# A change to a kernel

A Trainium2 kernel in raw Bass. Each change is traced through the code before it is run; then its result is given, and at the end why.

## The inputs

From the reference program:

~~~python
kernel_name = 'mk_xattn_seq_d1_seqx_r4_33b51e'
~~~

The reference program's inputs, by name, type and shape:

~~~text
x: float32 [8, 512, 512]
ctx_2048: float32 [8, 1601, 512]
L0_xattn_ln1_w: float32 [512]
L0_xattn_ln1_b: float32 [512]
L0_xattn_ln2_w: float32 [512]
L0_xattn_ln2_b: float32 [512]
L0_xattn_maa_x: float32 [512]
L0_xattn_maa_w: float32 [512]
L0_xattn_maa_k: float32 [512]
L0_xattn_maa_v: float32 [512]
L0_xattn_maa_r: float32 [512]
L0_xattn_maa_g: float32 [512]
L0_xattn_maa_w1: float32 [512, 160]
L0_xattn_maa_w2: float32 [5, 32, 512]
L0_xattn_time_decay: float32 [512]
L0_xattn_decay_w1: float32 [512, 64]
L0_xattn_decay_w2: float32 [64, 512]
L0_xattn_faaaa: float32 [32, 16, 1]
L0_xattn_Wr: float32 [512, 512]
L0_xattn_Wk: float32 [512, 512]
L0_xattn_Wv: float32 [512, 512]
L0_xattn_Wg: float32 [512, 512]
L0_xattn_Wo: float32 [512, 512]
L0_xattn_gn_w: float32 [512]
L0_xattn_gn_b: float32 [512]
L0_xattn_fmaa_k: float32 [512]
L0_xattn_fmaa_r: float32 [512]
L0_xattn_fWk: float32 [512, 512]
L0_xattn_fWr: float32 [512, 512]
L0_xattn_fWv: float32 [512, 512]
~~~

## The kernel

This version passes the check below. Parts that the changes do not touch are left out, as marked.

~~~python
from contextlib import ExitStack
import numpy as np
import concourse.bass as bass
from concourse import mybir
F32 = mybir.dt.float32
BF16 = mybir.dt.bfloat16
ALU = mybir.AluOpType
ACT = mybir.ActivationFunctionType
P = 128
BATCH, T, C = 8, 512, 512
HEAD = 16
EPS = 1e-5
G = C // P
TILES = T // P
HG = P // HEAD
J4 = 4
SLOTS = HEAD // 2
LORA = 32
DECAY = 64
KINDS = ("w", "k", "v", "r", "g")
# ... lines 21 to 35 stand in the diff
        self.read = [None, None]
    def take(self, read_sem=None, value=None, per_row=None):
        at = self.n % 2
        self.n += 1
        free, self.read[at] = self.read[at], (read_sem, value, per_row)
# ... lines 41 to 52 left out
def wait(eng, sem, value):
    if isinstance(value, int) and value <= 0:
        return
    eng.wait_ge(sem, value)
def rows_done(b, ahead):
    return min(b + ahead + 1, BATCH) if isinstance(b, int) else b + ahead + 1
def build(nc, dram, out):
    with ExitStack() as ctx:
        def sb(name, shape, dt=F32):
            return ctx.enter_context(nc.sbuf_tensor(name, shape, dt))
# ... lines 63 to 66 left out
        W = {n: sb(f"W_{n}", [P, G, C]) for n in BIG}
        small = {n: sb(f"c_{n}", dram[n].shape, dram[n].dtype) for n in SMALL}
        vecs = small["vecs"]
# ... lines 70 to 72 left out
        def vec(name, c):
            return vecs[:, VECS.index(name), c:c + 1]
        bufA = sb("bufA", [P, TILES, C])
        bufB = sb("bufB", [P, G, T + 1])
        bufD = sb("bufD", [P, G, T])
        x1 = sb("x1", [P, TILES, C])
        mixed = {k: sb(f"mixed_{k}", [P, G, T]) for k in "kvrg"}
# ... lines 80 to 95 stand in the diff
        yg = sb("yg", [P, G, T])
        ps_bc = [psum("ps_bc0"), psum("ps_bc1")]
# ... lines 98 to 100 left out
        big_in = {n: sem(f"{n}_in") for n in BIG}
        small_in, x_in, res_in, out_stored = sem("small_in"), sem("x_in"), sem("res_in"), sem("out_stored")
        stack_in = [sem("stack_in0"), sem("stack_in1")]
        consts_set = sem("consts_set")
# ... lines 105 to 112 stand in the diff
        gsd_set, grs_set, yn_set, z_set, yg_set = map(sem, ("gsd_set", "grs_set", "yn_set", "z_set", "yg_set"))
        ln_stats, ln_aggr, ln_sd, ln_rs, ln_norm, ln_out, ln_edge = (
            {n: sem(f"ln{n}_{name}") for n in (1, 2)}
            for name in ("stats", "aggr", "sd", "rs", "norm", "out", "edge"))
        sx_set, xxx_set, t_set, mul_set, mix_set, td_set = map(
            sem, ("sx_set", "xxx_set", "t_set", "mul_set", "mix_set", "td_set"))
# ... lines 119 to 124 stand in the diff
            return STACK * (2 * b + g // 2 + 1)
        block = ctx.enter_context(nc.Block())
# ... lines 127 to 172 left out
        def _(pe):
# ... lines 174 to 179 left out
            def product(dst, lhs, rhs):
                for c in range(G):
                    last = nc.tensor.matmul(dst, lhs(c), rhs(c), start=(c == 0), stop=(c == G - 1))
                return last
            def transposes(n, b):
                pe.wait_ge(ln_norm[n], TILES * (b + 1))
                for c in range(G):
                    dst = bank_of(a_banks, ln_out[n], G * b + c + 1, G)
                    for t in range(TILES):
                        last = nc.tensor.transpose(dst[:, P * t:P * t + P], bufA[:, t, P * c:P * c + P],
                                                   small["ident"][:])
                    last.then_inc(a_full, 1)
            def low_rank(b):
                pe.wait_ge(xxx_set, G * (b + 1))
# ... lines 194 to 208 stand in the diff
            def decay(b):
                pe.wait_ge(mix_set, MULS * b + G)
                for h in range(2):
                    dst = bank_of(a_banks, td_set, 2 * b + h + 1, 2)
                    product(dst[0:DECAY, 0:T // 2], lambda c: small["dec1"][:, c, :],
                            lambda c: bufA[:, c, T // 2 * h:T // 2 * (h + 1)]).then_inc(a_full, 1)
# ... lines 215 to 225 stand in the diff
                    last = product(dst[:, :], lambda c: w[:, c, cols], lambda c: mixed[kind][:, c, :])
                last.then_inc(a_full, 1)
            def broadcast(b, g, j):
                wait(pe, kv_set, (G * b + g) * HEAD + j - 1)
                nc.tensor.matmul(ps_bc[j % 2][:, :], small["sel_v"][:, j % J4, :],
                                 v_stack[:, g % 2, j // J4, :], start=True, stop=True).then_inc(bc_full, 1)
            def reduce(b, g, i):
                s = G * b + g
                pe.wait_ge(rs_set, SLOTS * s + i + 1)
                if i == 0:
                    wait(pe, y_set, s)
                for e in range(2):
# ... lines 238 to 244 stand in the diff
                wait(pe, gsd_set, s)
                nc.tensor.matmul(ps_f[:, :], small["ones"][:], diag[:, :], start=True, stop=True).then_inc(diag_full, 1)
            def centre(s):
                pe.wait_ge(y_set, s + 1)
                nc.tensor.matmul(ps_f[:, :], small["center"][:], fin_y[:, :], start=True, stop=True).then_inc(cen_full, 1)
            def variance(s):
                pe.wait_ge(sq_set, s + 1)
                nc.tensor.matmul(ps_f[:, :], small["avg"][:], fin_s[:, :], start=True, stop=True).then_inc(var_full, 1)
            def out_proj(b, t):
                dst = bank_of(d_banks, x1_set, TILES * b + t + 1, TILES)
                pe.wait_ge(yg_set, G * (b + 1))
                product(dst[:, :], lambda c: yg[:, c, P * t:P * t + P], lambda c: W["Wo"][:, c, :]).then_inc(d_full, 1)
            def receptance(b, t):
                dst = bank_of(a_banks, rth_set, TILES * b + t + 1, TILES)
                pe.wait_ge(xr_set, G * (b + 1))
                product(dst[:, :], lambda c: bufD[:, c, P * t:P * t + P], lambda c: W["fWr"][:, c, :]).then_inc(a_full, 1)
            def key(b, f):
                dst = bank_of(a_banks, relu_set, G * b + f + 1, G)
                pe.wait_ge(xk_set, G * (b + 1))
                product(dst[:, :], lambda c: W["fWk"][:, c, P * f:P * f + P], lambda c: bufA[:, c, :]).then_inc(a_full, 1)
            def value(b, t):
                dst = bank_of(d_banks, rk_set, TILES * b + t + 1, TILES)
# ... lines 267 to 333 stand in the diff
            with pe.Fori(1, BATCH - 1) as b:
                a_banks.enter(b)
# ... lines 336 to 354 left out
        def _(act):
            banks = Banks(ps_a, ACT_JOBS)
            def job():
                src, number, _ = banks.take()
                act.wait_ge(a_full, number)
                return src
            def norm_sd(n, b):
                act.wait_ge(ln_aggr[n], TILES * (b + 1))
                nc.scalar.activation(sd[n][:, :], mv[n][:, :, 1], ACT.Sqrt, bias=eps[:, :]).then_inc(ln_sd[n], 1)
            def norm_out(n, b):
# ... lines 365 to 369 left out
                for c in range(G):
                    src = job()
                    nc.scalar.activation(bufB[:, c, 1:T + 1], src[:, :], ACT.Identity, bias=vec(f"ln{n}_b", c),
                                         scale=vec(f"ln{n}_w", c)).then_inc(ln_out[n], 1)
# ... lines 374 to 384 stand in the diff
                src = job()
                if kind == "v":
                    wait(act, dv_set, s - 1)
                    nc.scalar.activation(pv[:, par, :], src[:, :], ACT.Copy).then_inc(v_set, 1)
# ... lines 389 to 396 left out
                elif kind == "k":
                    wait(act, kv_set, HEAD * (s - 1))
                    wait(act, diag_set, s - 1)
                    nc.scalar.activation(pk[:, par, :], src[:, :], ACT.Copy).then_inc(k_set, 1)
                elif kind == "r":
                    wait(act, rs_set, SLOTS * (s - 1))
# ... lines 403 to 418 stand in the diff
            def centred(s):
                act.wait_ge(cen_full, s + 1)
                nc.scalar.activation(fin_y[:, :], ps_f[:, :], ACT.Copy).then_inc(yc_set, 1)
                wait(act, yn_set, s)
                nc.scalar.activation(fin_s[:, :], ps_f[:, :], ACT.Square).then_inc(sq_set, 1)
            def group_sd(s):
                act.wait_ge(var_full, s + 1)
                nc.scalar.activation(fin_s[:, :], ps_f[:, :], ACT.Sqrt, bias=eps[:, :]).then_inc(gsd_set, 1)
            def group_affine(s, g):
                act.wait_ge(yn_set, s + 1)
                nc.scalar.activation(fin_y[:, :], fin_y[:, :], ACT.Identity, bias=half_gn[:, 1, g:g + 1],
                                     scale=half_gn[:, 0, g:g + 1]).then_inc(z_set, 1)
            def receptance(b, t):
                nc.scalar.activation(bufB[:, t, 0:T], job()[:, :], ACT.Tanh, scale=0.5).then_inc(rth_set, 1)
                act.wait_ge(rth_set, TILES * b + t + 1)
                nc.scalar.activation(bufB[:, t, 0:T], bufB[:, t, 0:T], ACT.Identity, bias=half[:, :],
                                     scale=0.5).then_inc(rr_set, 1)
            def key(b, f):
# ... lines 437 to 490 stand in the diff
                row(b, True, True)
            banks.leave()
            last = BATCH - 1
            row(last, True, False)
# ... lines 495 to 504 left out
        def _(dve):
            banks = Banks(ps_d, DVE_JOBS)
            def job():
                src, number, _ = banks.take()
# ... lines 509 to 518 stand in the diff
                    nc.vector.tensor_tensor(two[:, e, 1:T + 1], ps_bc[e][:, :], pk[:, par, :], ALU.mult)\
                        .then_inc(kv_set, 1)
                if i == 0:
                    dve.wait_ge(w_set, s + 1)
# ... lines 523 to 538 left out
            def sum_y(s):
                dve.wait_ge(red_done, SLOTS * (s + 1))
                dve.wait_ge(dv_set, s + 1)
                wait(dve, yg_set, s)
                nc.vector.tensor_tensor(fin_y[:, :], ps_y[:, :], diag[:, :], ALU.add).then_inc(y_set, 1)
            def group_rs(s):
                dve.wait_ge(gsd_set, s + 1)
# ... lines 546 to 553 stand in the diff
                dve.wait_ge(ln_stats[n], TILES * (b + 1))
                nc.vector.memset(wait_carrier[:, :], 0.0)
                for t in range(TILES):
                    nc.vector.bn_aggr(mv[n][:, t, :], stats[n][:, t, :]).then_inc(ln_aggr[n], 1)
            def norm(n, src, b):
# ... lines 559 to 562 left out
                    dve.wait_ge(td_set, 2 * rows_done(b, 1))
                for t in range(TILES):
# ... lines 565 to 571 stand in the diff
                                                   ALU.mult, ALU.add).then_inc(xxx_set, 1)
            def mixes(b, kind):
                if kind == "w":
                    dve.wait_ge(ln_out[1], G * (b + 1))
# ... lines 576 to 583 left out
            def residual(b, t):
                if t == 0:
                    dve.wait_ge(res_in, 16 * (b + 1))
                src = job()
# ... lines 588 to 602 stand in the diff
            def value(b, t):
                dve.wait_ge(rr_set, TILES * b + t + 1)
# ... lines 605 to 651 stand in the diff
            n = VECS.index("gn_w")
            nc.vector.tensor_scalar(half_gn[:, :, :], vecs[:, n:n + 2, :], 0.5, None, ALU.mult).then_inc(consts_set, 1)
            dve.wait_ge(x_in, 16)
            for t in range(TILES):
                norm_stats(1, bufA, 0, t)
# ... lines 657 to 665 stand in the diff
                row(b, True, True)
            banks.leave()
            last = BATCH - 1
            row(last, True, False)
# ... lines 670 to 680 left out
        def _(pool):
            def read_out(b, g, i):
                s = G * b + g
# ... lines 684 to 697 stand in the diff
                pool.wait_ge(grs_set, s + 1)
                nc.gpsimd.tensor_tensor(fin_y[:, :], fin_y[:, :], fin_s[:, :], ALU.mult).then_inc(yn_set, 1)
            def gated_y(b, g):
                s = G * b + g
                pool.wait_ge(z_set, s + 1)
# ... lines 703 to 709 stand in the diff
                    wait(pool, sum_set, TILES * (b - 1))
                else:
                    pool.wait_ge(mix_set, MULS * rows_done(b, 1))
                nc.gpsimd.tensor_copy(bufB[:, :, 0], small["states"][:, b, n - 1, :]).then_inc(ln_edge[n], 1)
            def shift(n, b, done):
# ... lines 715 to 720 left out
                for c in range(G):
                    pool.wait_ge(ln_out[n], G * b + c + 1)
                    nc.gpsimd.tensor_tensor(bufD[:, c, :], bufB[:, c, 0:T], bufB[:, c, 1:T + 1], ALU.subtract)\
                        .then_inc(done, 1)
            def mixes(b, kind):
                for c in range(G):
# ... lines 727 to 774 stand in the diff
            last = BATCH - 1
            row(last, True, False)
            normalise_y(G * BATCH - 1)
# ... lines 778 to 785 stand in the diff
    import ml_dtypes
    import concourse.bacc as bacc
    from concourse.bass_utils import run_bass_kernel_spmd
    a = {k.replace("L0_xattn_", ""): np.asarray(v) for k, v in inputs.items()}
# ... lines 790 to 797 left out
    eye, row, col = np.eye(P, dtype=np.float32), np.arange(P)[:, None], np.arange(P)[None, :]
    same_head = (row % HG == col % HG).astype(np.float32)
    arrays = {
        "x": a["x"],
# ... lines 802 to 810 stand in the diff
        "sel_r": np.stack([(np.arange(32)[None, :] == HG * jj + row // HEAD) for jj in range(J4)], axis=1)
        .astype(np.float32),
        "ones": (row // HEAD == col % HG).astype(np.float32),
        "avg": same_head / HEAD,
# ... lines 815 to 823 left out
    dram = {n: nc.dram_tensor(f"in_{n}", v.shape, mybir.dt.from_np(v.dtype), kind="ExternalInput").ap()
# ... lines 825 to 829 left out
~~~

## The check

Each version is built for the chip and then run in the instruction-level simulator with its race detector on. The run must end, and the outputs must be finite and agree with the reference within bounds. A version can fail by a data race, a semaphore race, a deadlock, NaN or inf, wrong values, a read of memory that it has not written, or a refusal by the build. The simulator fills memory that was never written with NaN and refuses most reads of bytes that still belong to an earlier tile.

## Change 1, to the kernel above

~~~diff
--- before.py
+++ after.py
@@ -21,15 +21,33 @@
 VECS = ("ln1_w", "ln1_b", "ln2_w", "ln2_b", "maa_x", "maa_w", "maa_k", "maa_v", "maa_r", "maa_g",
         "time_decay", "faaaa", "gn_w", "gn_b", "fmaa_k", "fmaa_r")
 BIG = ("Wv", "Wk", "Wr", "Wg", "Wo", "fWr", "fWk", "fWv")
-SMALL = ("vecs", "lora1", "lora2", "lora2g", "dec1", "dec2", "ident", "sel_v", "sel_r", "ones",
+SMALL = ("vecs", "lora1", "lora2", "dec1", "second", "ident", "sel_v", "sel_r", "ones",
          "avg", "center", "states", "s0")
 MIX_ORDER = ("w", "v", "k", "r", "g")
 MULS = len(KINDS) * G
 STACK = 3 * J4 * 16
 ACT_JOBS = 5 * G + 2 * G + 2 + 2 + TILES + G
 DVE_JOBS = MULS + 2 * TILES
-PROJECT_AT = {"v": 0, "k": 1, "w": 2, "r": 3, "g": 4}
-PROJECT_LAST = {"v": 4, "k": 5, "w": 6, "r": 7, "g": 7}
+PROJECTIONS = {
+    0: [(0, 1, "v")], 1: [(0, 1, "k")], 2: [(0, 1, "w")], 3: [(0, 1, "r")],
+    8: [(0, 2, "v"), (0, 0, "g")], 9: [(0, 2, "k")], 10: [(0, 2, "w"), (0, 2, "r")], 11: [(0, 1, "g")],
+    17: [(0, 3, "v")], 18: [(0, 3, "k")], 19: [(0, 3, "w"), (0, 2, "g")], 20: [(0, 3, "r")], 21: [(0, 3, "g")],
+    26: [(1, 0, "v")], 28: [(1, 0, "k")], 29: [(1, 0, "w")], 30: [(1, 0, "r")],
+}
+MIX_AT = {0: "g", 23: "w", 24: "v", 25: "k", 27: "r"}
+OUT_AT = {6: (0, 1), 7: (2, 3)}
+RECEPTANCE_AT = {12: (0, 1), 13: (2, 3)}
+KEY_AT = {14: (0, 1), 15: (2, 3)}
+VALUE_AT = {16: (0, 1), 17: (2,), 18: (3,)}
+TOTAL_AT = {17: (0, 1), 18: (2,), 19: (3,)}
+LN2_NORM, LN2_TRANSPOSE, LN2_SHIFT, CHANNEL_MIX = 8, 9, 10, 11
+LN1_STATS, LN1_NORM, LN1_TRANSPOSE, LN1_SHIFT, LOW_RANK_IN, LOW_RANK, DECAY_AT = 17, 18, 19, 20, 21, 22, 25
+STATE_BUF = [i % 3 for i in range(SLOTS)]
+STATE_AGO = [2, 2, 5] + [3] * (SLOTS - 3)
+GATE_BUF = [0, 1, 2, 0]
+GATE_AGO = [1, 4, 4, 3]
+def projections(b, slot, more):
+    return [(b + ahead, g, kind) for ahead, g, kind in PROJECTIONS.get(slot, ()) if more or not ahead]
 class Banks:
     def __init__(self, banks, jobs_per_row):
         self.banks, self.jobs, self.n, self.loop = banks, jobs_per_row, 0, 0
@@ -80,16 +98,16 @@
         mixed["w"] = bufA
         xxx = mixed["g"]
         t4 = sb("t4", [P, T])
-        tg = sb("tg", [LORA, T])
-        td = sb("td", [DECAY, T])
+        tanhs = sb("tanhs", [DECAY + LORA, T])
+        td, tg = tanhs[0:DECAY, :], tanhs[DECAY:DECAY + LORA, :]
         stats, mv, sd = ({n: sb(f"{name}{n}", shape) for n in (1, 2)} for name, shape in
                          (("stats", [P, TILES, 6]), ("mv", [P, TILES, 2]), ("sd", [P, TILES])))
-        pk, pr, pv, pw, gate = (sb(n, [P, 2, T]) for n in ("pk", "pr", "pv", "pw", "gate"))
-        act_tmp = sb("act_tmp", [P, T])
+        pk, pr, pv, pw = (sb(n, [P, 2, T]) for n in ("pk", "pr", "pv", "pw"))
+        gate = sb("gate", [P, 3, T])
         v_hi, v_mid, v_lo = (sb(n, [P, T], BF16) for n in ("v_hi", "v_mid", "v_lo"))
         v_rest = sb("v_rest", [P, T])
         v_stack = sb("v_stack", [3 * 32, 2, J4, T], BF16)
-        state = sb("state", [P, 2, 2, T + 1])
+        state = sb("state", [P, 3, 2, T + 1])
         diag = sb("diag", [P, T])
         fin_y = sb("fin_y", [P, T])
         fin_s = sb("fin_s", [P, T])
@@ -105,8 +123,8 @@
         a_full, d_full = sem("a_full"), sem("d_full")
         bc_full, kv_set, s0_set, scan_set, rs_set, red_done = map(
             sem, ("bc_full", "kv_set", "s0_set", "scan_set", "rs_set", "red_done"))
-        k_set, r_set, v_set, e_set, w_set, gp_set, th_set, gate_set = map(
-            sem, ("k_set", "r_set", "v_set", "e_set", "w_set", "gp_set", "th_set", "gate_set"))
+        k_set, r_set, v_set, e_set, w_set, th_set, gate_set = map(
+            sem, ("k_set", "r_set", "v_set", "e_set", "w_set", "th_set", "gate_set"))
         vhi_set, vrest_set, vmid_set, vlo_set = map(sem, ("vhi_set", "vrest_set", "vmid_set", "vlo_set"))
         diag_set, diag_full, dv_set, y_set, cen_full, yc_set, sq_set, var_full = map(
             sem, ("diag_set", "diag_full", "dv_set", "y_set", "cen_full", "yc_set", "sq_set", "var_full"))
@@ -119,6 +137,7 @@
         x1_set, sxc_set, xk_set, xr_set, rth_set, rr_set, relu_set, kk_set, rk_set, sum_set = map(
             sem, ("x1_set", "sxc_set", "xk_set", "xr_set", "rth_set", "rr_set", "relu_set", "kk_set", "rk_set",
                   "sum_set"))
+        gate_bank = {}
         x_rows = dram["x"].rearrange("b (n p) c -> b p n c", p=P)
         out_rows = out.rearrange("b (n p) c -> b p n c", p=P)
         def stack_loaded(b, g):
@@ -194,15 +213,16 @@
                 dst = bank_of(a_banks, t_set, 2 * b + 1, 2)
                 product(dst[:, :], lambda c: small["lora1"][:, c, 0:P], lambda c: xxx[:, c, :]).then_inc(a_full, 1)
                 dst = bank_of(a_banks, t_set, 2 * b + 2, 2)
-                product(dst[0:LORA, :], lambda c: small["lora1"][:, c, P:P + LORA],
+                product(dst[DECAY:DECAY + LORA, :], lambda c: small["lora1"][:, c, P:P + LORA],
                         lambda c: xxx[:, c, :]).then_inc(a_full, 1)
-            def mixes(b, kind):
+            def mixes(b, kind, chunks):
                 f = KINDS.index(kind)
-                pe.wait_ge(t_set, 2 * (b + 1))
-                for c in range(G):
+                if chunks[0] == 0:
+                    pe.wait_ge(t_set, 2 * (b + 1))
+                for c in chunks:
                     dst = bank_of(d_banks, mul_set, MULS * b + G * MIX_ORDER.index(kind) + c + 1, MULS)
                     if kind == "g":
-                        lhs, rhs = small["lora2g"][:, P * c:P * c + P], tg[:, :]
+                        lhs, rhs = small["second"][DECAY:DECAY + LORA, P * c:P * c + P], tg
                     else:
                         lhs, rhs = small["lora2"][LORA * f:LORA * f + LORA, P * c:P * c + P], t4[LORA * f:LORA * f + LORA, :]
                     nc.tensor.matmul(dst[:, :], lhs, rhs, start=True, stop=True).then_inc(d_full, 1)
@@ -215,11 +235,13 @@
             def project(b, g, kind):
                 s = G * b + g
                 cols = slice(P * g, P * g + P)
-                read_sem = {"v": vhi_set, "k": k_set, "w": e_set, "r": r_set, "g": th_set}[kind]
+                read_sem = {"v": vhi_set, "k": k_set, "w": e_set, "r": r_set, "g": gate_set}[kind]
                 dst = bank_of(a_banks, read_sem, s + 1, G)
+                if kind == "g":
+                    assert gate_bank.setdefault(g, dst) is dst
                 if kind == "w":
                     pe.wait_ge(td_set, 2 * (b + 1))
-                    last = nc.tensor.matmul(dst[:, :], small["dec2"][:, cols], td[:, :], start=True, stop=True)
+                    last = nc.tensor.matmul(dst[:, :], small["second"][0:DECAY, cols], td, start=True, stop=True)
                 else:
                     pe.wait_ge(mix_set, MULS * b + G * (MIX_ORDER.index(kind) + 1))
                     w = W["W" + kind]
@@ -238,7 +260,7 @@
                     j = 2 * i + e
                     q = j // J4
                     last = nc.tensor.matmul(ps_y[32 * q:32 * q + 32, :], small["sel_r"][:, j % J4, :],
-                                            state[:, i % 2, e, 0:T], start=(j % J4 == 0), stop=(j % J4 == J4 - 1))
+                                            state[:, STATE_BUF[i], e, 0:T], start=(j % J4 == 0), stop=(j % J4 == J4 - 1))
                 last.then_inc(red_done, 1)
             def diagonal(s):
                 pe.wait_ge(diag_set, s + 1)
@@ -267,67 +289,67 @@
                 pe.wait_ge(kk_set, G * (b + 1))
                 product(dst[:, :], lambda c: bufD[:, c, P * t:P * t + P], lambda c: W["fWv"][:, c, :]).then_inc(d_full, 1)
             def row(b, prev, more):
-                for g in range(G):
+                for slot in range(G * SLOTS):
+                    g, i = divmod(slot, SLOTS)
                     s = G * b + g
-                    for i in range(SLOTS):
-                        if i == 0:
-                            pe.wait_ge(stack_in[g % 2], stack_loaded(b, g))
-                        broadcast(b, g, 2 * i)
-                        broadcast(b, g, 2 * i + 1)
-                        if i > 0:
-                            reduce(b, g, i - 1)
-                        elif g > 0:
-                            reduce(b, g - 1, SLOTS - 1)
-                        elif prev:
-                            reduce(b - 1, G - 1, SLOTS - 1)
-                        if (g > 0 or prev) and i == 1:
-                            centre(s - 1)
-                        if g < G - 1:
-                            for kind in [k for k, at in PROJECT_AT.items() if at == i]:
-                                project(b, g + 1, kind)
-                        elif more:
-                            for kind in [k for k, at in PROJECT_LAST.items() if at == i]:
-                                project(b + 1, 0, kind)
-                        if (g > 0 or prev) and i == 2:
-                            variance(s - 1)
-                        if i == 6:
-                            diagonal(s)
-                        if prev and g == 0 and i >= 5:
-                            for t in ((0,), (1,), (2, 3))[i - 5]:
-                                out_proj(b - 1, t)
-                        if prev and g == 1 and i == 1:
-                            transposes(2, b - 1)
-                        if prev and g == 1 and i in (4, 5):
-                            receptance(b - 1, 2 * (i - 4))
-                            receptance(b - 1, 2 * (i - 4) + 1)
-                        if prev and g == 1 and i in (6, 7):
-                            key(b - 1, 2 * (i - 6))
-                            key(b - 1, 2 * (i - 6) + 1)
-                        if prev and g == 2 and i < TILES:
-                            value(b - 1, i)
-                        if more and g == 2 and i == 4:
-                            transposes(1, b + 1)
-                        if more and g == 2 and i == 6:
-                            low_rank(b + 1)
-                        if more and g == 2 and i == 7:
-                            mixes(b + 1, "w")
-                        if more and g == 3 and i < 4:
-                            mixes(b + 1, MIX_ORDER[i + 1])
-                        if more and g == 3 and i == 1:
-                            decay(b + 1)
+                    finish = g > 0 or prev
+                    if i == 0:
+                        pe.wait_ge(stack_in[g % 2], stack_loaded(b, g))
+                    broadcast(b, g, 2 * i)
+                    broadcast(b, g, 2 * i + 1)
+                    if i == 6:
+                        diagonal(s)
+                    kind = MIX_AT.get(slot)
+                    mix = kind and (more or kind == "g")
+                    if mix:
+                        mixes(b + (kind != "g"), kind, (0, 1))
+                    if prev:
+                        for t in OUT_AT.get(slot, ()):
+                            out_proj(b - 1, t)
+                        for t in RECEPTANCE_AT.get(slot, ()):
+                            receptance(b - 1, t)
+                        for f in KEY_AT.get(slot, ()):
+                            key(b - 1, f)
+                        for t in VALUE_AT.get(slot, ()):
+                            value(b - 1, t)
+                    if more and slot == LOW_RANK:
+                        low_rank(b + 1)
+                    if more and slot == DECAY_AT:
+                        decay(b + 1)
+                    for at in projections(b, slot, more):
+                        project(*at)
+                    if finish and i == 1:
+                        centre(s - 1)
+                    if finish and i == 2:
+                        variance(s - 1)
+                    if prev and slot == LN2_TRANSPOSE:
+                        transposes(2, b - 1)
+                    if more and slot == LN1_TRANSPOSE:
+                        transposes(1, b + 1)
+                    if mix:
+                        mixes(b + (kind != "g"), kind, (2, 3))
+                    if i > 0:
+                        reduce(b, g, i - 1)
+                    elif g > 0:
+                        reduce(b, g - 1, SLOTS - 1)
+                    elif prev:
+                        reduce(b - 1, G - 1, SLOTS - 1)
             pe.wait_ge(small_in, 16 * len(SMALL))
             transposes(1, 0)
             low_rank(0)
-            mixes(0, "w")
-            mixes(0, "v")
-            mixes(0, "k")
+            mixes(0, "w", range(G))
+            mixes(0, "v", range(G))
             decay(0)
-            mixes(0, "r")
-            mixes(0, "g")
-            for kind in PROJECT_LAST:
-                if kind != "w":
-                    pe.wait_ge(big_in["W" + kind], 16)
-                project(0, 0, kind)
+            mixes(0, "k", range(G))
+            pe.wait_ge(big_in["Wv"], 16)
+            project(0, 0, "v")
+            mixes(0, "r", range(G))
+            project(0, 0, "w")
+            pe.wait_ge(big_in["Wk"], 16)
+            project(0, 0, "k")
+            pe.wait_ge(big_in["Wr"], 16)
+            project(0, 0, "r")
+            pe.wait_ge(big_in["Wg"], 16)
             row(0, False, True)
             for n in ("Wo", "fWr", "fWk", "fWv"):
                 pe.wait_ge(big_in[n], 16)
@@ -374,11 +396,11 @@
             def low_rank(b):
                 wait(act, mul_set, MULS * b)
                 nc.scalar.activation(t4[:, :], job()[:, :], ACT.Tanh).then_inc(t_set, 1)
-                nc.scalar.activation(tg[:, :], job()[0:LORA, :], ACT.Tanh).then_inc(t_set, 1)
+                nc.scalar.activation(tg, job()[DECAY:DECAY + LORA, :], ACT.Tanh).then_inc(t_set, 1)
             def decay(b):
                 wait(act, e_set, G * b)
                 for h in range(2):
-                    nc.scalar.activation(td[:, T // 2 * h:T // 2 * (h + 1)], job()[0:DECAY, 0:T // 2],
+                    nc.scalar.activation(tanhs[0:DECAY, T // 2 * h:T // 2 * (h + 1)], job()[0:DECAY, 0:T // 2],
                                          ACT.Tanh).then_inc(td_set, 1)
             def project(b, g, kind):
                 s, par = G * b + g, g % 2
@@ -403,16 +425,13 @@
                     wait(act, diag_set, s - 1)
                     nc.scalar.activation(pr[:, par, :], src[:, :], ACT.Copy).then_inc(r_set, 1)
                 elif kind == "w":
-                    wait(act, gate_set, s)
-                    nc.scalar.activation(act_tmp[:, :], src[:, :], ACT.Exp, bias=vec("time_decay", g)).then_inc(e_set, 1)
+                    wait(act, scan_set, HEAD * (s - 1))
+                    nc.scalar.activation(pw[:, par, :], src[:, :], ACT.Exp, bias=vec("time_decay", g)).then_inc(e_set, 1)
                     act.wait_ge(e_set, s + 1)
-                    wait(act, scan_set, HEAD * (s - 1))
-                    nc.scalar.activation(pw[:, par, :], act_tmp[:, :], ACT.Exp, scale=-1.0).then_inc(w_set, 1)
+                    nc.scalar.activation(pw[:, par, :], pw[:, par, :], ACT.Exp, scale=-1.0).then_inc(w_set, 1)
                 else:
-                    wait(act, yg_set, s - 1)
-                    nc.scalar.activation(gate[:, par, :], src[:, :], ACT.Copy).then_inc(gp_set, 1)
-                    act.wait_ge(w_set, s + 1)
-                    nc.scalar.activation(act_tmp[:, :], src[:, :], ACT.Tanh, scale=0.5).then_inc(th_set, 1)
+                    wait(act, yg_set, s + 1 - GATE_AGO[g])
+                    nc.scalar.activation(gate[:, GATE_BUF[g], :], src[:, :], ACT.Tanh, scale=0.5).then_inc(th_set, 1)
             def v_middle(s):
                 act.wait_ge(vrest_set, s + 1)
                 nc.scalar.activation(v_mid[:, :], v_rest[:, :], ACT.Copy).then_inc(vmid_set, 1)
@@ -437,54 +456,51 @@
                 if f == 0:
                     act.wait_ge(rth_set, TILES * (b + 1))
                 nc.scalar.activation(bufD[:, f, :], job()[:, :], ACT.Relu).then_inc(relu_set, 1)
+                act.wait_ge(relu_set, G * b + f + 1)
+                nc.scalar.activation(bufD[:, f, :], bufD[:, f, :], ACT.Square).then_inc(kk_set, 1)
             def row(b, prev, more):
-                for g in range(G):
+                for slot in range(G * SLOTS):
+                    g, i = divmod(slot, SLOTS)
                     s = G * b + g
-                    for i in range(SLOTS):
-                        if (g > 0 or prev) and i == 1:
-                            centred(s - 1)
-                        if (g > 0 or prev) and i == 4:
-                            group_affine(s - 1, (g - 1) % G)
-                        if g < G - 1:
-                            for kind in [k for k, at in PROJECT_AT.items() if at == i]:
-                                project(b, g + 1, kind)
-                            if i == PROJECT_AT["v"] + 1:
-                                v_middle(s + 1)
-                        elif more:
-                            for kind in [k for k, at in PROJECT_LAST.items() if at == i]:
-                                project(b + 1, 0, kind)
-                            if i == PROJECT_LAST["v"] + 1:
-                                v_middle(s + 1)
-                        if (g > 0 or prev) and i == 2:
-                            group_sd(s - 1)
-                        if prev and g == 1 and i == 0:
+                    finish = g > 0 or prev
+                    if finish and i == 5:
+                        group_affine(s - 1, (g - 1) % G)
+                    if prev:
+                        if slot == LN2_NORM - 1:
                             norm_sd(2, b - 1)
-                        if prev and g == 1 and i == 1:
-                            norm_out(2, b - 1)
-                        if prev and g == 1 and i in (4, 5):
-                            receptance(b - 1, 2 * (i - 4))
-                            receptance(b - 1, 2 * (i - 4) + 1)
-                        if prev and g == 1 and i in (6, 7):
-                            key(b - 1, 2 * (i - 6))
-                            key(b - 1, 2 * (i - 6) + 1)
-                        if more and g == 2 and i == 3:
-                            norm_sd(1, b + 1)
-                        if more and g == 2 and i == 4:
-                            norm_out(1, b + 1)
-                        if more and g == 2 and i == 6:
-                            low_rank(b + 1)
-                        if more and g == 3 and i == 1:
-                            decay(b + 1)
+                        for t in RECEPTANCE_AT.get(slot, ()):
+                            receptance(b - 1, t)
+                        for f in KEY_AT.get(slot, ()):
+                            key(b - 1, f)
+                    if more and slot == LN1_NORM - 1:
+                        norm_sd(1, b + 1)
+                    if more and slot == LOW_RANK:
+                        low_rank(b + 1)
+                    if more and slot == DECAY_AT:
+                        decay(b + 1)
+                    for row_, group, kind in projections(b, slot - 1, more):
+                        if kind == "v":
+                            v_middle(G * row_ + group)
+                    for at in projections(b, slot, more):
+                        project(*at)
+                    if finish and i == 1:
+                        centred(s - 1)
+                    if finish and i == 2:
+                        group_sd(s - 1)
+                    if prev and slot == LN2_TRANSPOSE:
+                        norm_out(2, b - 1)
+                    if more and slot == LN1_TRANSPOSE:
+                        norm_out(1, b + 1)
             act.wait_ge(small_in, 16 * len(SMALL))
             act.wait_ge(consts_set, 3)
             norm_sd(1, 0)
             norm_out(1, 0)
             low_rank(0)
             decay(0)
-            for kind in PROJECT_LAST:
+            project(0, 0, "v")
+            v_middle(0)
+            for kind in "wkr":
                 project(0, 0, kind)
-                if kind == "v":
-                    v_middle(0)
             row(0, False, True)
             with act.Fori(1, BATCH - 1) as b:
                 banks.enter(b)
@@ -509,10 +525,10 @@
                 dve.wait_ge(d_full, number)
                 return src
             def pair(b, g, i):
-                s, par, two = G * b + g, g % 2, state[:, i % 2]
+                s, par, two = G * b + g, g % 2, state[:, STATE_BUF[i]]
                 if i == 0:
                     dve.wait_ge(k_set, s + 1)
-                wait(dve, red_done, SLOTS * s + i - 1)
+                wait(dve, red_done, SLOTS * s + i + 1 - STATE_AGO[i])
                 nc.vector.tensor_copy(two[:, :, 0], small["s0"][:, b, g, 2 * i:2 * i + 2]).then_inc(s0_set, 1)
                 for e in range(2):
                     dve.wait_ge(bc_full, HEAD * s + 2 * i + e + 1)
@@ -546,8 +562,8 @@
                 nc.vector.reciprocal(fin_s[:, :], fin_s[:, :]).then_inc(grs_set, 1)
             def gate_silu(b, g):
                 dve.wait_ge(th_set, G * b + g + 1)
-                nc.vector.scalar_tensor_tensor(gate[:, g % 2, :], act_tmp[:, :], 1.0, gate[:, g % 2, :],
-                                               ALU.add, ALU.mult).then_inc(gate_set, 1)
+                nc.vector.scalar_tensor_tensor(gate[:, GATE_BUF[g], :], gate[:, GATE_BUF[g], :], 1.0,
+                                               gate_bank[g][:, :], ALU.add, ALU.mult).then_inc(gate_set, 1)
             def norm_stats(n, src, b, t):
                 nc.vector.bn_stats(stats[n][:, t, :], src[:, t, :]).then_inc(ln_stats[n], 1)
             def norm_aggr(n, b):
@@ -565,7 +581,7 @@
                     nc.vector.tensor_scalar(bufA[:, t, :], src[:, t, :], mv[n][:, t, 0:1], sd[n][:, t:t + 1],
                                             ALU.subtract, ALU.mult).then_inc(ln_norm[n], 1)
             def low_rank_in(b):
-                wait(dve, th_set, G * b)
+                wait(dve, gate_set, G * b)
                 for c in range(G):
                     dve.wait_ge(sx_set, G * b + c + 1)
                     nc.vector.scalar_tensor_tensor(xxx[:, c, :], bufD[:, c, :], vec("maa_x", c), bufB[:, c, 1:T + 1],
@@ -588,15 +604,16 @@
                 nc.vector.tensor_tensor(x1[:, t, :], src[:, :], x1[:, t, :], ALU.add).then_inc(x1_set, 1)
                 dve.wait_ge(x1_set, TILES * b + t + 1)
                 norm_stats(2, x1, b, t)
-            def channel_mix(b, name, into, done):
-                for c in range(G):
+            def channel_mix(b, name, into, done, chunks=range(G)):
+                for c in chunks:
                     if name == "fmaa_k":
                         dve.wait_ge(sxc_set, G * b + c + 1)
                     nc.vector.scalar_tensor_tensor(into[:, c, :], bufD[:, c, :], vec(name, c), bufB[:, c, 1:T + 1],
                                                    ALU.mult, ALU.add).then_inc(done, 1)
-            def key_mix(b):
-                dve.wait_ge(ln_out[2], G * (b + 1))
-                channel_mix(b, "fmaa_k", bufA, xk_set)
+            def key_mix(b, chunks=range(G)):
+                if chunks[0] == 0:
+                    dve.wait_ge(ln_out[2], G * (b + 1))
+                channel_mix(b, "fmaa_k", bufA, xk_set, chunks)
             def receptance_mix(b):
                 dve.wait_ge(xk_set, G * (b + 1))
                 channel_mix(b, "fmaa_r", bufD, xr_set)
@@ -605,47 +622,48 @@
                 src = job()
                 nc.vector.tensor_tensor(bufB[:, t, 0:T], src[:, :], bufB[:, t, 0:T], ALU.mult).then_inc(rk_set, 1)
             def row(b, prev, more):
-                for g in range(G):
+                for slot in range(G * SLOTS):
+                    g, i = divmod(slot, SLOTS)
                     s = G * b + g
-                    for i in range(SLOTS):
-                        pair(b, g, i)
-                        if (g > 0 or prev) and i == 0:
-                            sum_y(s - 1)
-                        if (g > 0 or prev) and i == 3:
-                            group_rs(s - 1)
-                        if i == 5:
-                            diagonal(b, g)
-                        if i == 7:
-                            diagonal_v(b, g)
-                        if g < G - 1 and i == PROJECT_AT["g"] + 1:
-                            gate_silu(b, g + 1)
-                        if g == G - 1 and more and i == PROJECT_LAST["g"]:
-                            gate_silu(b + 1, 0)
-                        if prev and g == 0 and i >= 5:
-                            for t in ((0,), (1,), (2, 3))[i - 5]:
-                                residual(b - 1, t)
-                        if prev and g == 1 and i == 0:
+                    finish = g > 0 or prev
+                    pair(b, g, i)
+                    if finish and i == 1:
+                        sum_y(s - 1)
+                    if finish and i == 3:
+                        group_rs(s - 1)
+                    if i == 5:
+                        diagonal(b, g)
+                    if i == 7:
+                        diagonal_v(b, g)
+                    for row_, group, kind in projections(b, slot, more):
+                        if kind == "g":
+                            gate_silu(row_, group)
+                    kind = MIX_AT.get(slot)
+                    if kind and (more or kind == "g"):
+                        mixes(b + (kind != "g"), kind)
+                    if prev:
+                        for t in OUT_AT.get(slot, ()):
+                            residual(b - 1, t)
+                        if slot == LN2_NORM - 1:
                             norm_aggr(2, b - 1)
+                        if slot == LN2_NORM:
                             norm(2, x1, b - 1)
-                        if prev and g == 1 and i == 2:
-                            key_mix(b - 1)
-                        if prev and g == 1 and i == 3:
+                        if slot == CHANNEL_MIX - 1:
+                            key_mix(b - 1, (0, 1))
+                        if slot == CHANNEL_MIX:
+                            key_mix(b - 1, (2, 3))
                             receptance_mix(b - 1)
-                        if prev and g == 2 and i < TILES:
-                            value(b - 1, i)
-                        if more and g == 2 and i == 3:
-                            dve.wait_ge(x_in, 16 * (b + 2))
-                            for t in range(TILES):
-                                norm_stats(1, bufA, b + 1, t)
-                            norm_aggr(1, b + 1)
-                        if more and g == 2 and i == 4:
-                            norm(1, bufA, b + 1)
-                        if more and g == 2 and i == 5:
-                            low_rank_in(b + 1)
-                        if more and g == 2 and i == 7:
-                            mixes(b + 1, "w")
-                        if more and g == 3 and i < 4:
-                            mixes(b + 1, MIX_ORDER[i + 1])
+                        for t in VALUE_AT.get(slot, ()):
+                            value(b - 1, t)
+                    if more and slot == LN1_STATS:
+                        dve.wait_ge(x_in, 16 * (b + 2))
+                        for t in range(TILES):
+                            norm_stats(1, bufA, b + 1, t)
+                        norm_aggr(1, b + 1)
+                    if more and slot == LN1_NORM:
+                        norm(1, bufA, b + 1)
+                    if more and slot == LOW_RANK_IN:
+                        low_rank_in(b + 1)
             nc.vector.memset(eps[:, :], EPS).then_inc(consts_set, 1)
             nc.vector.memset(half[:, :], 0.5).then_inc(consts_set, 1)
             dve.wait_ge(small_in, 16 * len(SMALL))
@@ -657,9 +675,8 @@
             norm_aggr(1, 0)
             norm(1, bufA, 0)
             low_rank_in(0)
-            for kind in MIX_ORDER:
+            for kind in MIX_ORDER[:-1]:
                 mixes(0, kind)
-            gate_silu(0, 0)
             row(0, False, True)
             with dve.Fori(1, BATCH - 1) as b:
                 banks.enter(b)
@@ -684,14 +701,14 @@
                 if i == 0:
                     pool.wait_ge(r_set, s + 1)
                 pool.wait_ge(scan_set, HEAD * s + 2 * i + 2)
-                nc.gpsimd.tensor_tensor(state[:, i % 2, :, 0:T], state[:, i % 2, :, 0:T],
+                nc.gpsimd.tensor_tensor(state[:, STATE_BUF[i], :, 0:T], state[:, STATE_BUF[i], :, 0:T],
                                         pr[:, g % 2, :].unsqueeze(1).to_broadcast([P, 2, T]), ALU.mult)\
                     .then_inc(rs_set, 1)
-            def v_parts(b, g):
-                s = G * b + g
+            def v_less_first(s, g):
                 pool.wait_ge(vhi_set, s + 1)
                 wait(pool, vlo_set, s)
                 nc.gpsimd.tensor_tensor(v_rest[:, :], pv[:, g % 2, :], v_hi[:, :], ALU.subtract).then_inc(vrest_set, 1)
+            def v_third(s):
                 pool.wait_ge(vmid_set, s + 1)
                 nc.gpsimd.tensor_tensor(v_lo[:, :], v_rest[:, :], v_mid[:, :], ALU.subtract).then_inc(vlo_set, 1)
             def normalise_y(s):
@@ -703,7 +720,7 @@
                 pool.wait_ge(gate_set, s + 1)
                 if g == 0:
                     wait(pool, x1_set, TILES * b)
-                nc.gpsimd.tensor_tensor(yg[:, g, :], fin_y[:, :], gate[:, g % 2, :], ALU.mult).then_inc(yg_set, 1)
+                nc.gpsimd.tensor_tensor(yg[:, g, :], fin_y[:, :], gate[:, GATE_BUF[g], :], ALU.mult).then_inc(yg_set, 1)
             def edge(n, b):
                 if n == 1:
                     wait(pool, mix_set, MULS * b)
@@ -727,48 +744,44 @@
                     pool.wait_ge(mul_set, MULS * b + G * MIX_ORDER.index(kind) + c + 1)
                     nc.gpsimd.tensor_tensor(mixed[kind][:, c, :], mixed[kind][:, c, :], bufB[:, c, 1:T + 1], ALU.add)\
                         .then_inc(mix_set, 1)
-            def square(b, f):
-                pool.wait_ge(relu_set, G * b + f + 1)
-                nc.gpsimd.tensor_tensor(bufD[:, f, :], bufD[:, f, :], bufD[:, f, :], ALU.mult).then_inc(kk_set, 1)
             def total(b, t):
                 pool.wait_ge(rk_set, TILES * b + t + 1)
                 nc.gpsimd.tensor_tensor(x1[:, t, :], x1[:, t, :], bufB[:, t, 0:T], ALU.add).then_inc(sum_set, 1)
             def row(b, prev, more):
-                for g in range(G):
+                for slot in range(G * SLOTS):
+                    g, i = divmod(slot, SLOTS)
                     s = G * b + g
-                    for i in range(SLOTS):
-                        read_out(b, g, i)
-                        if g < G - 1 and i == PROJECT_AT["v"]:
-                            v_parts(b, g + 1)
-                        if g == G - 1 and more and i == PROJECT_LAST["v"]:
-                            v_parts(b + 1, 0)
-                        if (g > 0 or prev) and i == 3:
-                            normalise_y(s - 1)
-                        if i == 4 and g > 0:
-                            gated_y(b, g - 1)
-                        if i == 4 and g == 0 and prev:
-                            gated_y(b - 1, G - 1)
-                        if prev and g == 1 and i == 1:
-                            edge(2, b - 1)
-                            shift(2, b - 1, sxc_set)
-                        if prev and g == 1 and i in (6, 7):
-                            square(b - 1, 2 * (i - 6))
-                            square(b - 1, 2 * (i - 6) + 1)
-                        if prev and g == 2 and i < TILES:
-                            total(b - 1, i)
-                        if more and g == 2 and i == 4:
-                            edge(1, b + 1)
-                            shift(1, b + 1, sx_set)
-                        if more and g == 2 and i == 7:
-                            mixes(b + 1, "w")
-                        if more and g == 3 and i < 4:
-                            mixes(b + 1, MIX_ORDER[i + 1])
+                    finish = g > 0 or prev
+                    read_out(b, g, i)
+                    if finish and i == 4:
+                        normalise_y(s - 1)
+                    if finish and i == 5:
+                        gated_y(*((b, g - 1) if g > 0 else (b - 1, G - 1)))
+                    for row_, group, kind in projections(b, slot - 1, more):
+                        if kind == "v":
+                            v_third(G * row_ + group)
+                    for row_, group, kind in projections(b, slot, more):
+                        if kind == "v":
+                            v_less_first(G * row_ + group, group)
+                    kind = MIX_AT.get(slot)
+                    if kind and (more or kind == "g"):
+                        mixes(b + (kind != "g"), kind)
+                    if prev and slot == LN2_SHIFT:
+                        edge(2, b - 1)
+                        shift(2, b - 1, sxc_set)
+                    if prev:
+                        for t in TOTAL_AT.get(slot, ()):
+                            total(b - 1, t)
+                    if more and slot == LN1_SHIFT:
+                        edge(1, b + 1)
+                        shift(1, b + 1, sx_set)
             pool.wait_ge(small_in, 16 * len(SMALL))
             edge(1, 0)
             shift(1, 0, sx_set)
-            for kind in MIX_ORDER:
+            for kind in MIX_ORDER[:-1]:
                 mixes(0, kind)
-            v_parts(0, 0)
+            v_less_first(0, 0)
+            v_third(0)
             row(0, False, True)
             with pool.Fori(1, BATCH - 1) as b:
                 row(b, True, True)
@@ -778,8 +791,6 @@
             gated_y(last, G - 1)
             edge(2, last)
             shift(2, last, sxc_set)
-            for f in range(G):
-                square(last, f)
             for t in range(TILES):
                 total(last, t)
 def kernel(**inputs):
@@ -802,9 +813,8 @@
         "vecs": np.stack([channel_major(vectors[n]) for n in VECS], axis=1),
         "lora1": chunks(a["maa_w1"]),
         "lora2": a["maa_w2"][:4].reshape(4 * LORA, C),
-        "lora2g": a["maa_w2"][4],
         "dec1": chunks(a["decay_w1"]),
-        "dec2": a["decay_w2"],
+        "second": np.concatenate([a["decay_w2"], a["maa_w2"][4]]),
         "ident": eye,
         "sel_v": np.stack([((np.arange(96)[:, None] % 32) == HG * jj + col // HEAD) for jj in range(J4)], axis=1)
         .astype(ml_dtypes.bfloat16),
~~~

### Trace

**Step 1. Hunks in order.**
- Tables: `SMALL` goes from 14 names to 13. `PROJECTIONS`, `MIX_AT` and others give slots. `STATE_BUF`, `STATE_AGO`, `GATE_BUF` and `GATE_AGO` are new.
- Buffers: `tanhs` holds `td` (partitions 0:64) and `tg` (64:96). `gate` has 3 buffers, `state` has 3, and `act_tmp` is gone.
- Semaphores: `gp_set` is gone and `gate_bank = {}` is new.
- PE: second LoRA product goes to `dst[64:96]`; mixes are split; the g bank is released by `gate_set`; row order and prelude change.
- ACT: `pw` in place, Tanh into `gate`, Square after Relu.
- DVE: `pair` waits, `gate_silu` reads PSUM, `key_mix` is split, row slots move.
- Pool: `v_parts` splits, `square` is removed, slots move.
- Host: `second` is `[96, 512]`.

**Step 2. Space.** The changes in bytes per partition are: second -2048, tanhs -2048, gate +2048, act_tmp -2048, state 12312-8208 = +4104. The net is +8.
The printed sum is: W 65536; bufA, bufB, bufD, x1 and mixed 65552; t4 and tanhs 4096; stats 288; pk to pw 16384; gate 6144; v parts 5120; v_stack 8192; state 12312; diag and fin 6144; yg 8192. That makes 197960.
Small tensors are about 13824, so the total is about 211784, plus tiny hidden constants, against about 208 KiB. It fits, with about 1.2 KB left.

**Step 3. Operands.** `tg` starts at partition 64 with K=32, and `second[64:96]` starts there too. The output at PSUM partition 64 with M=32 is a legal column tile. `td` and `second[0:64]` both start at 0.
`gate_silu` has one PSUM tensor and one SBUF tensor, and the Trainium skill's PSUM page allows VectorE one PSUM input. Output is SBUF.
The value is (tanh(x/2)+1)·x, with the 0.5 in `half_gn`, as before.

**Step 4. Does `gate_bank.setdefault(g, dst) is dst` hold?** A-jobs in the prelude: transposes 0-3, low_rank 4-5, decay 6-7, v w k r 8-11.
- Row 0: slots 0-3 take 12-15; slot 8 has v=16, g0=17; k=18; w, r=19, 20; g1=21; v3=22; k3=23; w3=24; g2=25; transposes 26-29; r3=30; g3=31. The row ends at 40.
- Middle row from an even start: v k w r 0-3; v=4, g0=5; k=6; transposes 7-10; w, r=11, 12; g1=13; receptance and key 14-21; v3=22, k3=23, w3=24, g2=25, transposes 26-29, r3=30, g3=31. The total is 40 = `ACT_JOBS`.
- Last row: w3=24, g2=25, r3=26, g3=27.

Every g job is odd, so the same bank. The inner `enter` and `leave` are left out, but 40 is even.

**Step 5. Do ACT and PE agree on job order?** In a slot PE runs receptance, key, low_rank, decay, projects, transposes. ACT runs the same, with `norm_out` last. The preludes match: v, then "wkr". On the D side, mix slots {0,23,24,25,27} never meet slots {6,7,16,17,18}. A middle row has 4+4+4+16 = 28 = `DVE_JOBS`.

**Step 6. Gate bank and buffer.** ACT reads the bank and raises `th_set`; DVE waits `th_set` and reads; PE refills after `gate_set`. No two engines touch the bank at once.
Buffers: g=0 follows the former row's g=3, needing `yg_set` ≥ s = s+1-1. g=1 and g=2 follow themselves 4 back. g=3 follows g=0, 3 back. All match `GATE_AGO`.
Gates are ready at slots 8, 11, 19 and 21; their `gated_y` runs at slots 13, 21, 29 and 5 of the next row.

**Step 7. State ring.** `STATE_BUF` is 0,1,2,0,1,2,0,1. At i=0 the last user is i=6 (2 back), at i=1 it is i=7 (2 back), at i=2 it is i=5 of the former group (5 back), and after that 3. The wait `SLOTS*s + i + 1 - STATE_AGO[i]` is exactly that user's `red_done`.
PE reduces n-1 at the end of slot n, and DVE in slot n needs at most n-2. `sum_y` needs `red_done` = 8s from slot i=0 and runs at i=1. `reduce(…, 0)` and `centre` need its `y_set`, and on DVE `sum_y` precedes `mixes`. No cycle.

**Step 8. In-place writes.** `pw` first waits `scan_set` ≥ 16(s-1), which covers group s-2, then `e_set` before the second Exp; the scan waits `w_set`. Square waits `relu_set`, and `value` waits `kk_set`. The pool tail drops `square`, while ACT's `key` now supplies it. `tg` is rewritten after `mul_set` ≥ MULS·b, which includes g. `td` is rewritten after `e_set` ≥ G·b.

**Step 9. Deferred g mix.** Row b's g mix runs at slot 0. It reads bufB and bufD, which the second norm rewrites from slot 9. `edge(2, b-1)` waits `mix_set` ≥ 20(b+1), met after slot 0. `xxx` is rewritten at slot 21 after `gate_set` ≥ G(b+1), and `gate_silu` for g=3 stands earlier in that slot.
PE's project between the mix halves at slot 0 needs only the v mix. At slot 25 decay needs the w mix (slot 23) and centre needs `sum_y`; both are served.

**Step 10. Prelude.** ACT `v_middle(0)` waits for Pool, which first finishes the r mix. PE issues `mixes(0, "r")` after project v and before anything needing ACT past v. It closes.

**Step 11. Channel mix.** aggr 7, norm 8, transposes 9, shift and key mix 10, rest 11, receptance 12-13, key 14-15, value 16-18, total 17-19. `key_mix` chunks 0,1 wait `ln_out[2]`, so bufA's transposes are finished. `edge(1, b+1)` at slot 20 waits `sum_set` ≥ 4b, reached at 19.

**Step 12. DMA order.** Can DVE's `x_in` wait, moved from slot 19 to 17, deadlock? The x load needs keys from slot 15. If the DMA queue placed the stack load of group 3 (now v at 17, its third part at 18) ahead of it, DVE at 17 would block Pool at 18. Those queue lines are left out, so this remains open. An x load placed directly before that stack load is harmless.

**Step 13. Weighing.** No printed line yields a race or wrong value. The riskiest new access is DVE's read of `gate_bank[g]`, closed by the `gate_set` release in `bank_of` and the parity count. The remaining risk is a deadlock through the unseen DMA order, then the narrow space. The forecast is a pass.

Verdict before the run: it passes the check (chance of passing: 75 in 100).

### Result

The version passed the check.

## Why change 1 passed

A near version deadlocked:

~~~text
DeadlockException: Deadlock detected!
simulate(): machine quiescent with 20 timeline(s) still parked — deadlock:
  core 0 I-122: parked on SemWait { wait: SyncWait { sync_type: semaphore, id: 131, ant_name: Some("vhi_set"), wait_mode: sem_ge_imm, wait_value: Some(4), wait_reg: None }, receive_overhead_ns: 0 }
  core 0 I-2474: parked on SemWait { wait: SyncWait { sync_type: semaphore, id: 147, ant_name: Some("yg_set"), wait_mode: sem_ge_imm, wait_value: Some(1), wait_reg: None }, receive_overhead_ns: 8 }
[cut]
~~~

From that version to this one (the hunks that bear on the fault; 7 others are left out):

~~~diff
--- before.py
+++ after.py
@@ -30,7 +30,7 @@
 DVE_JOBS = MULS + 2 * TILES
 PROJECTIONS = {
-    0: [(0, 1, "v")], 1: [(0, 1, "k")], 2: [(0, 1, "w")], 3: [(0, 0, "g")], 5: [(0, 1, "r")],
-    8: [(0, 2, "v"), (0, 1, "g")], 9: [(0, 2, "k")], 10: [(0, 2, "w"), (0, 2, "r")], 11: [(0, 2, "g")],
-    17: [(0, 3, "v")], 18: [(0, 3, "k")], 19: [(0, 3, "w")], 20: [(0, 3, "r")], 21: [(0, 3, "g")],
+    0: [(0, 1, "v")], 1: [(0, 1, "k")], 2: [(0, 1, "w")], 3: [(0, 1, "r")],
+    8: [(0, 2, "v"), (0, 0, "g")], 9: [(0, 2, "k")], 10: [(0, 2, "w"), (0, 2, "r")], 11: [(0, 1, "g")],
+    17: [(0, 3, "v")], 18: [(0, 3, "k")], 19: [(0, 3, "w"), (0, 2, "g")], 20: [(0, 3, "r")], 21: [(0, 3, "g")],
     26: [(1, 0, "v")], 28: [(1, 0, "k")], 29: [(1, 0, "w")], 30: [(1, 0, "r")],
 }
@@ -45,4 +45,6 @@
 STATE_BUF = [i % 3 for i in range(SLOTS)]
 STATE_AGO = [2, 2, 5] + [3] * (SLOTS - 3)
+GATE_BUF = [0, 1, 2, 0]
+GATE_AGO = [1, 4, 4, 3]
 def projections(b, slot, more):
     return [(b + ahead, g, kind) for ahead, g, kind in PROJECTIONS.get(slot, ()) if more or not ahead]
@@ -101,6 +103,6 @@
         stats, mv, sd = ({n: sb(f"{name}{n}", shape) for n in (1, 2)} for name, shape in
                          (("stats", [P, TILES, 6]), ("mv", [P, TILES, 2]), ("sd", [P, TILES])))
-        pk, pr, pv, pw, gate = (sb(n, [P, 2, T]) for n in ("pk", "pr", "pv", "pw", "gate"))
-        act_tmp = sb("act_tmp", [P, T])
+        pk, pr, pv, pw = (sb(n, [P, 2, T]) for n in ("pk", "pr", "pv", "pw"))
+        gate = sb("gate", [P, 3, T])
         v_hi, v_mid, v_lo = (sb(n, [P, T], BF16) for n in ("v_hi", "v_mid", "v_lo"))
         v_rest = sb("v_rest", [P, T])
@@ -426,8 +431,6 @@
                     nc.scalar.activation(pw[:, par, :], pw[:, par, :], ACT.Exp, scale=-1.0).then_inc(w_set, 1)
                 else:
-                    wait(act, yg_set, s - 1)
-                    nc.scalar.activation(gate[:, par, :], src[:, :], ACT.Copy).then_inc(gp_set, 1)
-                    wait(act, gate_set, s)
-                    nc.scalar.activation(act_tmp[:, :], src[:, :], ACT.Tanh, scale=0.5).then_inc(th_set, 1)
+                    wait(act, yg_set, s + 1 - GATE_AGO[g])
+                    nc.scalar.activation(gate[:, GATE_BUF[g], :], src[:, :], ACT.Tanh, scale=0.5).then_inc(th_set, 1)
             def v_middle(s):
                 act.wait_ge(vrest_set, s + 1)
~~~

The easiest place to break is ACT's wait before it reuses a gate buffer. `gated_y` raises `yg_set` only after `z_set`, which ACT's own `group_affine` raises at `i == 5`. An early gate projection can therefore make ACT wait for its own later instruction.

In the near version, `11: [(0, 2, "g")]` with two buffers made ACT run `wait(act, yg_set, s - 1)` for s=2 at slot 11, so it needed `yg_set` ≥ 1. The first increment needs `group_affine(0)`, at slot 13 on ACT. ACT's queue is in order, so this deadlocks on every schedule. The message's `yg_set` with `wait_value: Some(1)` fits it. The `vhi_set` wait for 4 is likely downstream, since group 3's v is projected at slot 17. The message does not name the engines.

Here `wait(act, yg_set, s + 1 - GATE_AGO[g])` and the new slots keep every producer earlier. In row 0, g=1 (slot 11) and g=2 (slot 19) give -2 and -1, and `wait` skips them. g=3 at slot 21 needs 1, met by slot 13's work. In a later row, g=0 at slot 8 needs 4b, met after `gated_y` at slot 5. The rule comes from the code's waits, plus the skill's strict FIFO for ScalarE.

The trace in hindsight. The forecast was right. 

Step 6 decided the gate buffers: its distances match `GATE_AGO`, and it lists gates at "slots 8, 11, 19 and 21" against `gated_y` at "slots 13, 21, 29 and 5". It never set the `yg_set` wait values against those slots or noted that `z_set` comes from ACT itself. The reuse was closed for overwriting, and the liveness risk seen in the near version was left implicit. Step 13 named the bank read as riskiest instead.

Step 12 rested on left-out queue lines; the pass settles that DMA-order doubt for the simulator. It also settles Step 2's narrow space and Step 4's unseen `enter` and `leave`, since the build's assertion held. Behaviour on the chip was not run.

To carry over. When a projection moves earlier or its buffer count changes, compute the reuse wait for each group in the first row and in a later row. Check that its producer chain, including parts issued by the waiting engine itself, lies in an earlier slot.
